# Two-layer grouped-query attention followed by a routed eight-expert feed-forward block

A Trainium2 kernel in raw Bass, and a series of changes to it. Each change is traced through the code, then its result is given.

Each of the five engines runs its own program, and counting semaphores, mostly wrapped in `Event` objects, order them. In the pass loop PE writes attention scores into two halves of `ps_s`, ACT exponentiates them into six `probs` buffers, Pool masks the first layer's diagonal blocks, PE accumulates the values in `ps_o`, and DVE copies those sums out. Each pass handles two batch entries through both layers, stores residual rows in `acc`, and scatters every token twice into per-expert ranges of `rows`. A second phase walks 39 tiles of 128 routed rows: SP loads a tile, PE, ACT and DVE compute the expert, and Pool adds the result into `acc` by row index. SP then loads `acc` for a final normalisation and stores the output.

## The inputs

The reference program's inputs, by name, type and shape:

~~~text
L0_attn_hidden: float32 [4, 512, 128]
L0_attn_norm1_w: float32 [128]
L0_attn_norm2_w: float32 [128]
L0_attn_g_wq: float32 [128, 128]
L0_attn_g_kv_down: float32 [128, 32]
L0_attn_g_k_up: float32 [32, 32]
L0_attn_g_v_up: float32 [32, 32]
L0_attn_g_wo: float32 [128, 128]
L0_attn_l_wq: float32 [128, 128]
L0_attn_l_wk: float32 [128, 32]
L0_attn_l_wv: float32 [128, 32]
L0_attn_l_wo: float32 [128, 128]
L0_ffn_router_w: float32 [8, 128]
L0_ffn_gate_w: float32 [8, 512, 128]
L0_ffn_up_w: float32 [8, 512, 128]
L0_ffn_down_w: float32 [8, 128, 512]
~~~

## The kernel

This version passes the check below. Parts that the changes do not touch are left out, as marked.

~~~python
from contextlib import ExitStack
import concourse.bass as bass
import numpy as np
from concourse import mybir
ALU = mybir.AluOpType
ACT = mybir.ActivationFunctionType
AX = mybir.AxisListType
F32 = mybir.dt.float32
F16 = mybir.dt.float16
I32 = mybir.dt.int32
U32 = mybir.dt.uint32
P = 128
D = 128
H, KVH, HD = 16, 4, 8
REP = H // KVH
LAT = 32
WIN = 32
B, S = 4, 512
T = B * S
QT = S // P
HALVES = 2
PASSES = B // HALVES
NH = H + KVH
E, F = 8, 512
FC = F // P
QKV = NH * HD + KVH * HD
TERMS = 4
HW = TERMS * HD
SCALE = float(np.float32(1.0) / np.sqrt(np.float32(HD)))
BASES = (1000000.0, 10000.0)
RMS_EPS, LN_EPS = 1e-6, 1e-5
MASKED = -30000.0
PAD = 64
BLK = 64
MB = S // BLK
ROW = 132
CAP = T + P
PADROW = E * CAP
TILES = (2 * T + E * (P - 1)) // P
assert TILES == 39
GROUPS = (24, MB)
def rope_tables():
    out = np.empty((P, 2, 2, QT, HD // 2), np.float32)
    for l, base in enumerate(BASES):
        inv = (np.float32(1.0) / np.power(np.float32(base), np.arange(0, HD, 2, dtype=np.float32) / np.float32(HD))).astype(np.float32)
        ang = (np.arange(S, dtype=np.float32)[:, None] * inv[None, :]).astype(np.float32)
        for n, f in enumerate((np.cos, np.sin)):
            out[:, l, n] = f(ang).astype(np.float32).reshape(QT, P, HD // 2).transpose(1, 0, 2)
    return out
def window_bias():
    key = np.arange(P)[:, None] - BLK
    diff = np.arange(BLK)[None, :] - key
    block = np.where((diff >= 0) & (diff < WIN), 0.0, MASKED).astype(np.float16)
    return np.ascontiguousarray(np.broadcast_to(block[:, None, :], (P, REP, BLK)).reshape(P, REP * BLK))
def constants():
    upper = np.triu(np.ones((P, P)), 1)
# ... lines 57 to 59 left out
    shift[:, 2 * E] = T + np.arange(P)
    return {
        "rope": rope_tables(),
        "eye": np.eye(P, dtype=np.float32),
        "ones": np.ones((P, P), np.float32),
        "half": np.concatenate([np.eye(P), upper, np.ones((P, P))], 1).astype(np.float16),
        "window": window_bias(),
        "expert": shift,
        "tile_no": np.broadcast_to(np.arange(TILES, dtype=np.float32)[:, None], (P, TILES, E)).reshape(P, TILES * E).copy(),
        "ids": np.arange(T, dtype=np.float32).reshape(T // P, P).T.copy(),
    }
class Event:
    def __init__(self, sem, per, skip=0):
        self.sem, self.per, self.skip = sem, per, skip
    def at(self, it, k):
        return it * self.per + (self.skip + k)
class Chain:
    def __init__(self, eng, sem, it=0, per=0, base=0):
        self.eng, self.sem, self.it, self.per, self.n, self.base = eng, sem, it, per, 0, base
    def do(self, ins):
        ins.then_inc(self.sem, 1)
        self.n += 1
    def sync(self):
        self.eng.wait_ge(self.sem, self.it * self.per + (self.base + self.n))
    def step(self, ins):
        self.do(ins)
        self.sync()
def tell(eng, ins, event, it, k):
    ins.then_inc(event.sem, 1)
    eng.wait_ge(event.sem, event.at(it, k))
class Lease:
    def __init__(self, last, per_pass_last):
        self.event, self.k = last, per_pass_last
        self.before_pass = True
    def wait_free(self, pe, it):
        k = self.k - (self.event.per if self.before_pass else 0)
        assert self.event.skip + k >= 0
        pe.wait_ge(self.event.sem, self.event.at(it, k))
    def lend(self, event, k):
        self.event, self.k, self.before_pass = event, k, False
def block_program(nc: bass.Bass, x_tok, x_feat, w_qkv1, w_kv_down_t, w_kv_up, w_qkv2, wo, norm_w,
                  router_t, gate_t, up_t, down_t, rope, eye, ones, half, window, expert, tile_no, ids, out):
    rows = nc.dram_tensor("routed_rows", [E * CAP + P, ROW], F32, kind="Internal").ap()
    acc = nc.dram_tensor("residual_rows", [T + P, D], F32, kind="Internal").ap()
    with ExitStack() as ctx:
        def sb(name, shape, dt=F32):
            return ctx.enter_context(nc.sbuf_tensor(name, shape, dt))
        def sem(name):
            return ctx.enter_context(nc.semaphore(name))
        def events(name, per1, per2):
            sems = [sem(f"{name}{u}") for u in range(HALVES)]
            return [[Event(sems[u], per1 + per2, l * per1) for u in range(HALVES)] for l in range(2)]
        rope_sb = sb("rope_sb", [P, 2, 2, QT, HD // 2])
        eye_sb = sb("eye_sb", [P, P])
        ones_sb = sb("ones_sb", [P, P])
        half_sb = sb("half_sb", [P, 3, P], F16)
        window_sb = sb("window_sb", [P, REP * BLK], F16)
        expert_sb = sb("expert_sb", [P, 4 * E])
        tile_no_sb = sb("tile_no_sb", [P, TILES, E])
        ids_sb = sb("ids_sb", [P, T // P])
        wq1 = sb("wq1", [P, D])
# ... lines 121 to 152 left out
        PN = 6
# ... lines 154 to 170 left out
        ps_s = ctx.enter_context(nc.psum_tensor("ps_s", [P, 2, 1024], F32))
        ps_o = ctx.enter_context(nc.psum_tensor("ps_o", [P, 2, 512], F32))
        ps_w = ctx.enter_context(nc.psum_tensor("ps_w", [P, 2, 512], F32))
# ... lines 174 to 188 left out
        qT_a = events("qT_a", 1, 1)
        qT_b = events("qT_b", 1, 1)
        kT_ready = events("kT_ready", 1, 1)
        scores = Event(sem("scores"), 2 * sum(GROUPS))
        exped = Event(sem("exped"), 2 * sum(GROUPS))
        masked = [Event(sem(f"masked{u}"), GROUPS[0]) for u in range(HALVES)]
        pv = Event(sem("pv"), 2 * sum(GROUPS))
        o_out = events("o_out", 2, 4)
        o_turned = events("o_turned", 2, 4)
        on_part = events("on_part", 2, 4)
        on_turned = events("on_turned", 1, 1)
        oT_ready = events("oT_ready", 1, 1)
        proj_ready = events("proj_ready", 1, 1)
        x2_ready = [Event(sem(f"x2_ready{u}"), 1) for u in range(HALVES)]
        x2_turned = [Event(sem(f"x2_turned{u}"), 1) for u in range(HALVES)]
        x2T_ready = [Event(sem(f"x2T_ready{u}"), 1) for u in range(HALVES)]
        z_ready = [Event(sem(f"z_ready{u}"), 1) for u in range(HALVES)]
        zc_ready = [Event(sem(f"zc_ready{u}"), 1) for u in range(HALVES)]
        zsq_ready = [Event(sem(f"zsq_ready{u}"), 1) for u in range(HALVES)]
        zarg_ready = [Event(sem(f"zarg_ready{u}"), 1) for u in range(HALVES)]
        zln_ready = [Event(sem(f"zln_ready{u}"), 1) for u in range(HALVES)]
        zguess_ready = [Event(sem(f"zguess_ready{u}"), 1) for u in range(HALVES)]
        x1_ready = [Event(sem(f"x1_ready{u}"), 1) for u in range(HALVES)]
        x1_turned = [Event(sem(f"x1_turned{u}"), 1) for u in range(HALVES)]
        x1T_ready = [Event(sem(f"x1T_ready{u}"), 1) for u in range(HALVES)]
        logits_ready = [Event(sem(f"logits_ready{u}"), 1) for u in range(HALVES)]
        logits_out = [Event(sem(f"logits_out{u}"), 1) for u in range(HALVES)]
        gap_ready = [Event(sem(f"gap_ready{u}"), 1) for u in range(HALVES)]
        ratio_ready = [Event(sem(f"ratio_ready{u}"), 1) for u in range(HALVES)]
        sel_ready = [Event(sem(f"sel_ready{u}"), 1) for u in range(HALVES)]
        ranks_ready = [Event(sem(f"ranks_ready{u}"), 1) for u in range(HALVES)]
        ranks_out = [Event(sem(f"ranks_out{u}"), 1) for u in range(HALVES)]
        slots_ready = [Event(sem(f"slots_ready{u}"), 1) for u in range(HALVES)]
        scattered = [Event(sem(f"scattered{u}"), 2 * QT * 16) for u in range(HALVES)]
        stored = [Event(sem(f"stored{u}"), 16) for u in range(HALVES)]
        dve_own = sem("dve_own")
        act_own = sem("act_own")
        pool_own = sem("pool_own")
        pool_passed = sem("pool_passed")
        first = {(0, 0): 0, (0, 1): GROUPS[0], (1, 0): 2 * GROUPS[0], (1, 1): 2 * GROUPS[0] + GROUPS[1]}
        LAG = 3
        te_sb = sb("te_sb", [P, TILES + 1], I32)
        row_sb = sb("row_sb", [P, TILES + 1], I32)
        end_sb = sb("end_sb", [P, E], I32)
        mean_w = sb("mean_w", [P, E])
        c_f = [sb(f"c_f{n}", [P, E]) for n in range(4)]
        c_i = sb("c_i", [P, E], I32)
        c_t = [sb(f"c_t{n}", [P, TILES, E]) for n in range(3)]
        c_r = [sb(f"c_r{n}", [P, TILES + 1]) for n in range(2)]
        xs = [sb(f"xs{n}", [P, ROW]) for n in range(2)]
        xsT = [sb(f"xsT{n}", [P, P]) for n in range(2)]
        idu = [sb(f"idu{n}", [P, 1], U32) for n in range(2)]
        ys = [sb(f"ys{n}", [P, D]) for n in range(2)]
        sg = [probs[n][:, 0:F] for n in range(2)]
        hid = [probs[2 + n][:, 0:F] for n in range(2)]
        hT = [probs[4 + n][:, 0:F] for n in range(2)]
        counted = sem("counted")
        wsum_ready = sem("wsum_ready")
        tables = sem("tables")
        padded = sem("padded")
        xs_loaded = [sem(f"xs_loaded{n}") for n in range(2)]
        xs_turned = sem("xs_turned")
        xsT_ready = sem("xsT_ready")
        idu_ready = sem("idu_ready")
        gu_ready = sem("gu_ready")
        silu_ready = sem("silu_ready")
        hid_ready = sem("hid_ready")
        hid_turned = sem("hid_turned")
        hT_ready = sem("hT_ready")
        y_ready = sem("y_ready")
        ys_ready = sem("ys_ready")
        added = sem("added")
        dump_set = sem("dump_set")
        fin_loaded = [sem(f"fin_loaded{u}") for u in range(B)]
        fin_c = sem("fin_c")
        fin_sq = sem("fin_sq")
        fin_arg = sem("fin_arg")
        fin_guess = sem("fin_guess")
        fin_ready = sem("fin_ready")
        fin_stored = sem("fin_stored")
        fin_z = [(x_in[0], x2[0]), (x_in[1], x2[1]), (z, zc), (xsq[0], xsq[1])]
        def groups1(n):
            c, g = divmod(n, 6)
            kt, js = [(0, (0, 1)), (0, (2, 3)), (1, (0, 1)), (1, (2, 3)), (2, (0, 1, 2, 3)), (3, (0, 1, 2, 3))][g]
            width = S - P * kt
            return kt, c, js, width, (512 if len(js) == 2 else width)
        def prob_heads(g, count, step, width):
            return probs[g % PN][:, 0:count * step].rearrange("p (h n) -> p h n", n=step)[:, :, 0:width]
        block = ctx.enter_context(nc.Block())
        @block.sync
        def _(sp):
            for dst, src in ((wq1[:, :], w_qkv1), (down_sb[:, :], w_kv_down_t), (up_kv_sb[:, :], w_kv_up),
                             (norm_sb[:, :], norm_w), (rope_sb[:, :, :, :, :], rope), (eye_sb[:, :], eye),
                             (half_sb[:, :, :], half.rearrange("p (n m) -> p n m", n=3)), (wraw2[:, :], w_qkv2)):
                sp.dma_start(dst, src).then_inc(loaded["consts"], 16)
            with sp.Fori(0, PASSES) as it:
                for u in range(HALVES):
                    sp.wait_ge(x1_ready[u].sem, x1_ready[u].at(it, 0))
                    tok = (it * HALVES + u) * S
                    sp.dma_start(x_in[u][:, :, :], x_tok[bass.ds(tok, S), :].rearrange("(t p) d -> p t d", p=P)).then_inc(x_loaded[u].sem, 16)
                    sp.dma_start(xT[u][:, :], x_feat[:, bass.ds(tok, S)]).then_inc(x_loaded[u].sem, 16)
                for u in range(HALVES):
                    sp.wait_ge(x1_ready[u].sem, x1_ready[u].at(it, 1))
                    tok = (it * HALVES + u) * S
                    sp.dma_start(acc[bass.ds(tok, S), :].rearrange("(t p) d -> p t d", p=P), x1[u][:, :, 0:D]).then_inc(stored[u].sem, 16)
            sp.wait_ge(pad_set, 1)
            sp.dma_start(rows[PADROW:PADROW + P, :], pad_rows[:, :]).then_inc(padded, 16)
            sp.dma_start(acc[T:T + P, :], pad_rows[:, 0:D]).then_inc(dump_set, 16)
            sp.wait_ge(tables, 1)
            for u in range(HALVES):
                sp.wait_ge(scattered[u].sem, scattered[u].per * PASSES)
            for e in range(E):
                end = sp.value_load(end_sb[0:1, e:e + 1], min_val=e * CAP, max_val=e * CAP + T)
                sp.dma_start(rows[bass.ds(end, P), :], pad_rows[:, :]).then_inc(padded, 16)
            sp.wait_ge(tables, 2)
            sp.wait_ge(padded, 16 * (E + 1))
            def load_tile(i, n):
                row = sp.value_load(row_sb[0:1, bass.ds(i, 1)], min_val=0, max_val=PADROW)
                sp.dma_start(xs[n][:, :], rows[bass.ds(row, P), :]).then_inc(xs_loaded[n], 16)
            load_tile(0, 0)
            load_tile(1, 1)
            with sp.Fori(0, (TILES - 1) // 2) as k:
                for n in range(2):
                    sp.wait_ge(xs_turned, 2 * k + (n + 1))
                    sp.wait_ge(idu_ready, 2 * k + (n + 1))
                    load_tile(2 * k + (n + 2), n)
            sp.wait_ge(added, 16 * TILES)
            for b in range(B):
                sp.dma_start(fin_z[b][0][:, :, :], acc[b * S:(b + 1) * S, :].rearrange("(t p) d -> p t d", p=P)).then_inc(fin_loaded[b], 16)
            for b in range(B):
                sp.wait_ge(fin_ready, b + 1)
                sp.dma_start(out[b, :, :].rearrange("(t p) d -> p t d", p=P), fin_z[b][0][:, :, :]).then_inc(fin_stored, 16)
            sp.wait_ge(fin_stored, 16 * B)
            for u in range(HALVES):
                sp.wait_ge(stored[u].sem, stored[u].per * PASSES)
        @block.gpsimd
        def _(pool):
            for u in range(HALVES):
                nc.gpsimd.memset(kT[u][:, :, :].bitcast(F32), 0.0).then_inc(pool_own, 1)
                nc.gpsimd.memset(v2[u][:, :, :, :], 0.0).then_inc(pool_own, 1)
                nc.gpsimd.memset(v1[u][:, :, :, :, :], 0.0).then_inc(pool_own, 1)
            pool.wait_ge(pool_own, 6)
            for u in range(HALVES):
                nc.gpsimd.memset(v1[u][:, :, :, 0, HD:HD + 1], 1.0).then_inc(pool_own, 1)
                nc.gpsimd.memset(v1[u][:, :, :, 1, 3 * HD:3 * HD + 1], 1.0).then_inc(pool_own, 1)
                nc.gpsimd.memset(v2[u][:, 1:MB, :, HD:HD + 1], 1.0).then_inc(pool_own, 1)
            pool.wait_ge(pool_own, 12)
            for u in range(HALVES):
                nc.gpsimd.memset(v2[u][BLK:P, 0:1, :, HD:HD + 1], 1.0).then_inc(pool_own, 1)
            pool.wait_ge(pool_own, 14)
            pool.dma_start(gate_sb[:, :], gate_t).then_inc(loaded["mlp"], 16)
            pool.dma_start(up_sb[:, :], up_t).then_inc(loaded["mlp"], 16)
            pool.dma_start(mlp_down_sb[:, :], down_t).then_inc(loaded["mlp"], 16)
            def masks(it, u):
                for n in range(GROUPS[0]):
                    kt, c, js, width, step = groups1(n)
                    g = first[0, u] + n
                    pool.wait_ge(exped.sem, exped.at(it, g + 1))
                    pool.sem_inc(pool_passed, 1)
                    tri = prob_heads(g, len(js), step, P)
                    nc.gpsimd.affine_select(out=tri, in_=tri, compare_op=ALU.is_ge, fill=0.0, base=0,
                                            pattern=[[0, len(js)], [1, P]], channel_multiplier=-1).then_inc(masked[u].sem, 1)
            def scatter(it, u):
                pool.wait_ge(slots_ready[u].sem, slots_ready[u].at(it, 1))
                pool.sem_inc(pool_passed, 1)
                for t in range(QT):
                    for k in range(2):
                        nc.gpsimd.indirect_dma_start(rows, bass.IndirectOffsetOnAxis(ap=slot[u][:, k, t:t + 1], axis=0),
                                                     x1[u][:, t, :], None).then_inc(scattered[u].sem, 16)
            with pool.Fori(0, PASSES) as it:
                masks(it, 0)
                masks(it, 1)
                scatter(it, 0)
                scatter(it, 1)
            for u in range(HALVES):
                pool.wait_ge(stored[u].sem, stored[u].per * PASSES)
            def add_tile(i, n):
                pool.wait_ge(ys_ready, i + 1)
                pool.wait_ge(added, 16 * i)
                pool.sem_inc(pool_passed, 1)
                nc.gpsimd.indirect_dma_start(acc, bass.IndirectOffsetOnAxis(ap=idu[n][:, 0:1], axis=0), ys[n][:, :], None,
                                             compute_op=ALU.add).then_inc(added, 16)
            pool.wait_ge(dump_set, 16)
            with pool.Fori(0, (TILES - 1) // 2) as k:
                for n in range(2):
                    add_tile(2 * k + n, n)
            add_tile(TILES - 1, 0)
        @block.tensor
        def _(pe):
            pe.wait_ge(loaded["consts"], 16 * CONSTS)
            nc.tensor.matmul(ps_w[:, 0, 0:2 * KVH * HD], down_sb[:, :], up_kv_sb[:, :], start=True, stop=True).then_inc(fold_ready, 1)
            w = [Lease(ranks_out[1], 1), Lease(logits_out[1], 1)]
            o = [Lease(o_out[1][1], 4), Lease(o_out[1][1], 4)]
            def turn_x2(it, u):
                pe.wait_ge(x2_ready[u].sem, x2_ready[u].at(it, 1))
                w[0].wait_free(pe, it)
                for t in range(QT):
                    last = nc.tensor.transpose(ps_w[:, 0, P * t:P * t + P], x2[u][:, t, :], eye_sb[:, :])
                last.then_inc(x2_turned[u].sem, 1)
                w[0].lend(x2T_ready[u], 1)
            def project(it, l, u):
                if l == 0:
                    pe.wait_ge(x_loaded[u].sem, x_loaded[u].at(it, 32))
                else:
                    pe.wait_ge(x2T_ready[u].sem, x2T_ready[u].at(it, 1))
                for n in range(2):
                    w[n].wait_free(pe, it)
                    for t in range(2):
                        tile = 2 * n + t
                        last = nc.tensor.matmul(ps_w[:, n, 256 * t:256 * t + QKV], xT[u][:, P * tile:P * tile + P],
                                                wqkv[:, l, :], start=True, stop=True)
                    last.then_inc(qkv_ready[l][u].sem, 1)
                    w[n].lend(raw_ready[l][u], n + 1)
            def turn_heads(it, l, u):
                pe.wait_ge(split_ready[l][u].sem, split_ready[l][u].at(it, 1))
                flat = qk16[u][:, :, :, :, :].rearrange("p t h m d -> p t (h m d)")
                for n in range(2):
                    w[n].wait_free(pe, it)
                    bank = ps_w[:, n, :].bitcast(F16)
                    for t in range(2):
                        for c in range(REP):
                            last = nc.tensor.transpose(bank[:, 256 * c + P * t:256 * c + P * t + P],
                                                       flat[:, 2 * n + t, P * c:P * c + P], eye16)
                    last.then_inc(turned[l][u].sem, 1)
                    w[n].lend((qT_a, qT_b)[n][l][u], 1)
                w[0].wait_free(pe, it)
                bank = ps_w[:, 0, :].bitcast(F16)
                for t in range(QT):
                    last = nc.tensor.transpose(bank[:, P * t:P * t + P], flat[:, t, REP * P:REP * P + P], eye16)
                last.then_inc(turned[l][u].sem, 1)
                w[0].lend(kT_ready[l][u], 1)
            def attend(it, l, u):
                for event in (qT_a, qT_b, kT_ready):
                    pe.wait_ge(event[l][u].sem, event[l][u].at(it, 1))
                def score(n):
                    g = first[l, u] + n
                    pe.wait_ge(scores.sem, scores.at(it, 0))
                    pe.wait_ge(exped.sem, exped.at(it, max(g - 1, 0)))
                    if l == 0:
                        kt, c, js, width, step = groups1(n)
                        for h, j in enumerate(js):
                            last = nc.tensor.matmul(ps_s[:, g % 2, step * h:step * h + width],
                                                    kT[u][:, j, PAD + P * kt:PAD + P * kt + P],
                                                    qT[u][:, c, P * kt:S], start=True, stop=True)
                    else:
                        for j in range(KVH):
                            nc.tensor.matmul(ps_s[:, g % 2, 256 * j:256 * j + 256], eye16, window_sb[:, 0:REP * BLK],
                                             start=True, stop=False)
                            last = nc.tensor.matmul(ps_s[:, g % 2, 256 * j:256 * j + 256],
                                                    kT[u][:, j, BLK * n:BLK * n + P],
                                                    qT[u][:, :, BLK * n:BLK * n + BLK], start=False, stop=True)
                    last.then_inc(scores.sem, 1)
                def value(n):
                    g = first[l, u] + n
                    p = probs[g % PN]
                    if l == 0:
# ... lines 445 to 448 left out
                        for h, j in enumerate(js):
                            last = nc.tensor.matmul(ps_o[32 * j:32 * j + HW, c // 2, P * kt:S], v1[u][:, kt, j, c % 2, :],
                                                    p[:, step * h:step * h + width],
                                                    start=(kt == 0 and c % 2 == 0), stop=(kt == QT - 1 and c % 2 == 1),
                                                    skip_group_check=True)
                        if n % 12 == 11:
                            o[c // 2].lend(o_out[0][u], c // 2 + 1)
                    else:
                        pe.wait_ge(exped.sem, exped.at(it, g + 1))
                        t = n // 2
# ... lines 459 to 464 left out
                        if n % 2 == 1:
                            o[t % 2].lend(o_out[1][u], t + 1)
                    last.then_inc(pv.sem, 1)
                count = GROUPS[l]
                for n in range(count + LAG):
# ... lines 470 to 475 left out
            def finish(it, l, u):
# ... lines 477 to 502 left out
                for t in range(QT):
                    last = nc.tensor.matmul(ps_w[:, 1, P * t:P * t + P], oT[:, P * t:P * t + P], wo_sb[:, l, :], start=True, stop=True)
                last.then_inc(proj_ready[l][u].sem, 1)
                w[1].lend((x2_ready, z_ready)[l][u], 1)
            def route(it, u):
# ... lines 508 to 515 left out
                for t in range(QT):
                    last = nc.tensor.matmul(ps_w[:, 1, E * t:E * t + E], x1T[:, P * t:P * t + P], router_sb[:, :], start=True, stop=True)
                last.then_inc(logits_ready[u].sem, 1)
                w[1].lend(logits_out[u], 1)
                pe.wait_ge(sel_ready[u].sem, sel_ready[u].at(it, 1))
                w[0].wait_free(pe, it)
                chosen = sel16[:, :, :].rearrange("p t e -> p (t e)")
                nc.tensor.matmul(ps_w[:, 0, 0:QT * E], before16, chosen, start=True, stop=True)
                nc.tensor.matmul(ps_w[:, 0, 64:64 + QT * E], ones16, chosen, start=True, stop=True).then_inc(ranks_ready[u].sem, 1)
                w[0].lend(ranks_out[u], 1)
            pe.wait_ge(weights_ready, 3)
            pe.wait_ge(loaded["attn"], 16 * ATTN_LOADS)
            with pe.Fori(0, PASSES) as it:
                project(it, 0, 0)
                turn_heads(it, 0, 0)
                project(it, 0, 1)
                turn_heads(it, 0, 1)
                attend(it, 0, 0)
                finish(it, 0, 0)
                turn_x2(it, 0)
                project(it, 1, 0)
                turn_heads(it, 1, 0)
# ... lines 538 to 548 left out
            pe.wait_ge(wsum_ready, 1)
            nc.tensor.matmul(ps_w[:, 1, 0:E], ones_sb[:, :], c_f[3][:, :], start=True, stop=True).then_inc(counted, 1)
            def turn_rows(i, n, pair):
                pe.wait_ge(xs_loaded[n], 16 * (pair + 1))
                pe.wait_ge(xsT_ready, i)
                nc.tensor.transpose(ps_w[:, 0, 0:P], xs[n][:, 0:D], eye_sb[:, :]).then_inc(xs_turned, 1)
            def gate_up(i, n):
                e = pe.value_load(te_sb[0:1, bass.ds(i, 1)], min_val=0, max_val=E - 1)
                pe.wait_ge(xsT_ready, i + 1)
                nc.tensor.matmul(ps_s[:, n, 0:F], xsT[n][:, :], gate_sb[:, bass.ds(e * F, F)], start=True, stop=True)
                nc.tensor.matmul(ps_s[:, n, F:2 * F], xsT[n][:, :], up_sb[:, bass.ds(e * F, F)], start=True, stop=True).then_inc(gu_ready, 1)
            def turn_hidden(i, n):
                pe.wait_ge(hid_ready, i + 1)
                for f in range(FC):
                    last = nc.tensor.transpose(ps_o[:, n, P * f:P * f + P], hid[n][:, P * f:P * f + P], eye_sb[:, :])
                last.then_inc(hid_turned, 1)
            def down(i, n):
                e = pe.value_load(te_sb[0:1, bass.ds(i, 1)], min_val=0, max_val=E - 1)
                pe.wait_ge(hT_ready, i + 1)
                pe.wait_ge(ys_ready, i)
                for f in range(FC):
                    last = nc.tensor.matmul(ps_w[:, 1, 0:D], hT[n][:, P * f:P * f + P],
                                            mlp_down_sb[:, bass.ds(e * (FC * D) + f * D, D)], start=(f == 0), stop=(f == FC - 1))
                last.then_inc(y_ready, 1)
            pe.wait_ge(tables, 3)
            pe.wait_ge(loaded["mlp"], 48)
            turn_rows(0, 0, 0)
            gate_up(0, 0)
            turn_rows(1, 1, 0)
            with pe.Fori(0, (TILES - 1) // 2) as k:
                for n in range(2):
                    turn_hidden(2 * k + n, n)
                    gate_up(2 * k + (n + 1), 1 - n)
                    turn_rows(2 * k + (n + 2), n, k + 1)
                    down(2 * k + n, n)
            turn_hidden(TILES - 1, 0)
            down(TILES - 1, 0)
        @block.scalar
        def _(act):
# ... lines 588 to 592 left out
            def squares(it, l, u):
                if l == 0:
                    act.wait_ge(x_loaded[u].sem, x_loaded[u].at(it, 32))
                    act.wait_ge(arg_ready[0][u].sem, arg_ready[0][u].at(it, 0))
                    src = x_in[u]
                else:
                    act.wait_ge(x2_ready[u].sem, x2_ready[u].at(it, 1))
                    src = x2[u]
                nc.scalar.activation(xsq[u][:, :, :], src[:, :, :], ACT.Square).then_inc(sq_ready[l][u].sem, 1)
            def copy_x2(it, u):
                act.wait_ge(x2_turned[u].sem, x2_turned[u].at(it, 1))
                nc.scalar.copy(xT[u][:, :], ps_w[:, 0, :]).then_inc(x2T_ready[u].sem, 1)
            def copy_raw(it, l, u):
                act.wait_ge(split_ready[l][u].sem, split_ready[l][u].at(it, 0))
                act.wait_ge(v_ready[l][u].sem, v_ready[l][u].at(it, 0))
                for n in range(2):
                    act.wait_ge(qkv_ready[l][u].sem, qkv_ready[l][u].at(it, n + 1))
                    src = ps_w[:, n, :].rearrange("p (t n) -> p t n", t=2)[:, :, 0:QKV]
                    nc.scalar.copy(raw[u][:, 2 * n:2 * n + 2, :], src).then_inc(raw_ready[l][u].sem, 1)
                act.wait_ge(raw_ready[l][u].sem, raw_ready[l][u].at(it, 2))
                nc.scalar.activation(sq[u][:, :, :], raw[u][:, :, 0:NH * HD], ACT.Square).then_inc(sq_ready[l][u].sem, 1)
            def guess_root(it, l, u):
                act.wait_ge(arg_ready[l][u].sem, arg_ready[l][u].at(it, 1))
                nc.scalar.activation(inv[u][:, :, :], ms[u][:, :, :], ACT.Ln).then_inc(ln_ready[l][u].sem, 1)
                act.wait_ge(ln_ready[l][u].sem, ln_ready[l][u].at(it, 1))
                nc.scalar.activation(inv[u][:, :, :], inv[u][:, :, :], ACT.Exp, scale=-0.5).then_inc(guess_ready[l][u].sem, 1)
            def copy_queries(it, l, u):
                act.wait_ge(turned[l][u].sem, turned[l][u].at(it, 2))
                src = ps_w[:, 1, :].bitcast(F16).rearrange("p (c n) -> p c n", c=REP)
                nc.scalar.copy(qT[u][:, :, 256:512], src).then_inc(qT_b[l][u].sem, 1)
            def exponentials(it, l, u):
                for n in range(GROUPS[l]):
                    g = first[l, u] + n
                    act.wait_ge(scores.sem, scores.at(it, g + 1))
                    act.wait_ge(pv.sem, pv.at(it, max(g - PN + 1, 0)))
                    if l == 0:
                        kt, c, js, width, step = groups1(n)
                    else:
                        js, width, step = range(2), 512, 512
                    src = ps_s[:, g % 2, 0:len(js) * step].rearrange("p (h n) -> p h n", n=step)[:, :, 0:width]
                    nc.scalar.activation(prob_heads(g, len(js), step, width), src, ACT.Exp, scale=SCALE).then_inc(exped.sem, 1)
            def copy_outputs(it, l, u):
                act.wait_ge(on_turned[l][u].sem, on_turned[l][u].at(it, 1))
                nc.scalar.copy(oT[:, :], ps_w[:, 0, :]).then_inc(oT_ready[l][u].sem, 1)
            def norm_and_route(it, u):
                act.wait_ge(zc_ready[u].sem, zc_ready[u].at(it, 1))
                nc.scalar.activation(z[:, :, :], zc[:, :, :], ACT.Square).then_inc(zsq_ready[u].sem, 1)
                act.wait_ge(zarg_ready[u].sem, zarg_ready[u].at(it, 1))
                nc.scalar.activation(ln_s[:, 3, :], ln_s[:, 2, :], ACT.Ln).then_inc(zln_ready[u].sem, 1)
                act.wait_ge(zln_ready[u].sem, zln_ready[u].at(it, 1))
                nc.scalar.activation(ln_s[:, 3, :], ln_s[:, 3, :], ACT.Exp, scale=-0.5).then_inc(zguess_ready[u].sem, 1)
                act.wait_ge(x1_turned[u].sem, x1_turned[u].at(it, 1))
                nc.scalar.copy(x1T[:, :], ps_w[:, 0, :]).then_inc(x1T_ready[u].sem, 1)
                act.wait_ge(gap_ready[u].sem, gap_ready[u].at(it, 1))
                nc.scalar.activation(r_s[:, 5, :], r_s[:, 4, :], ACT.Exp).then_inc(ratio_ready[u].sem, 1)
            def prepare(it, l, u):
                squares(it, l, u)
                if l == 1:
                    copy_x2(it, u)
                copy_raw(it, l, u)
                guess_root(it, l, u)
                copy_queries(it, l, u)
# ... lines 655 to 669 left out
            def silu(i, n):
                act.wait_ge(gu_ready, i + 1)
                nc.scalar.activation(sg[n], ps_s[:, n, 0:F], ACT.Silu).then_inc(silu_ready, 1)
# ... lines 673 to 691 left out
        def _(dve):
# ... lines 693 to 708 left out
            def inverse_root(chain, y, v, a, b):
                chain.step(nc.vector.scalar_tensor_tensor(out=a, in0=y, scalar=-0.5, in1=v, op0=ALU.mult, op1=ALU.mult))
                chain.step(nc.vector.tensor_tensor(b, a, y, ALU.mult))
                return nc.vector.scalar_tensor_tensor(out=y, in0=b, scalar=1.5, in1=y, op0=ALU.add, op1=ALU.mult)
            def mean_squares(chain, it, l, u):
                dve.wait_ge(sq_ready[l][u].sem, sq_ready[l][u].at(it, 2))
                chain.do(nc.vector.tensor_reduce(ms[u][:, :, NH:NH + 1], xsq[u][:, :, :], AX.X, ALU.add))
                chain.step(nc.vector.tensor_reduce(ms[u][:, :, 0:NH], sq[u][:, :, :].rearrange("p t (h d) -> p t h d", d=HD), AX.X, ALU.add))
                x_ms = ms[u][:, :, NH:NH + 1]
                chain.step(nc.vector.tensor_scalar(x_ms, x_ms, 1.0 / D, RMS_EPS, ALU.mult, ALU.add))
                small = t_b[:, 0:QT].rearrange("p (t o) -> p t o", o=1)
                chain.step(nc.vector.tensor_scalar(small, x_ms, RMS_EPS, None, ALU.mult))
                tell(dve, nc.vector.scalar_tensor_tensor(out=ms[u][:, :, 0:NH], in0=ms[u][:, :, 0:NH], scalar=1.0 / HD,
                                                         in1=small.broadcast_to((P, QT, NH)), op0=ALU.mult, op1=ALU.add),
                     arg_ready[l][u], it, 1)
# ... lines 724 to 754 left out
            def copy_heads(chain, it, l, u):
                dve.wait_ge(turned[l][u].sem, turned[l][u].at(it, 1))
                src = ps_w[:, 0, :].bitcast(F16).rearrange("p (c n) -> p c n", c=REP)
                nc.vector.tensor_copy(qT[u][:, :, 0:256], src).then_inc(qT_a[l][u].sem, 1)
                dve.wait_ge(turned[l][u].sem, turned[l][u].at(it, 3))
                for j in range(KVH):
                    rows_j = slice(HW * j, HW * j + HW)
                    last = nc.vector.tensor_copy(kT[u][rows_j, j, PAD:PAD + S], ps_w[rows_j, 0, :].bitcast(F16)[:, 0:S])
                    if j < KVH - 1:
                        chain.do(last)
                last.then_inc(kT_ready[l][u].sem, 1)
            def normalise(chain, it, l, u):
                if l == 0:
                    for cb in range(2):
                        dve.wait_ge(pv.sem, pv.at(it, first[0, u] + 12 * (cb + 1)))
                        tell(dve, nc.vector.tensor_copy(o_sb[cb][:, :], ps_o[:, cb, :]), o_out[0][u], it, cb + 1)
                    for n in range(2):
# ... lines 772 to 777 left out
                else:
                    def copy_out(t):
                        dve.wait_ge(pv.sem, pv.at(it, first[1, u] + 2 * (t + 1)))
                        src = ps_o[:, t % 2, :].rearrange("p (m c q) -> p m c q", m=2, c=REP)
                        dst = o_sb[t % 2][:, :].rearrange("p (c m q) -> p m c q", m=2, c=REP)
                        tell(dve, nc.vector.tensor_copy(dst, src), o_out[1][u], it, t + 1)
# ... lines 784 to 793 left out
            def residual1(chain, it, u):
                dve.wait_ge(proj_ready[0][u].sem, proj_ready[0][u].at(it, 1))
                src = ps_w[:, 1, :].rearrange("p (t d) -> p t d", d=D)
                tell(dve, nc.vector.tensor_tensor(x2[u][:, :, :], src, x_in[u][:, :, :], ALU.add), x2_ready[u], it, 1)
# ... lines 798 to 857 left out
                def prepare(l, u):
                    mean_squares(chain, it, l, u)
                    rotate(chain, it, l, u)
                    copy_heads(chain, it, l, u)
# ... lines 862 to 900 left out
            own.step(nc.vector.scalar_tensor_tensor(out=c_t[0][:, :, :], in0=tile_no_sb[:, :, :], scalar=float(P),
                                                    in1=starts[:, :].unsqueeze(1).broadcast_to((P, TILES, E)), op0=ALU.mult, op1=ALU.add))
            own.step(nc.vector.tensor_tensor(c_t[0][:, :, :], c_t[0][:, :, :], c_t[2][:, :, :], ALU.mult))
            own.do(nc.vector.tensor_reduce(c_r[1][:, 0:TILES], c_t[0][:, :, :], AX.X, ALU.add))
            own.step(nc.vector.memset(c_r[1][:, TILES:TILES + 1], float(PADROW)))
            past = c_t[1][:, :, E - 1]
            own.step(nc.vector.scalar_tensor_tensor(out=c_r[1][:, 0:TILES], in0=past, scalar=float(PADROW), in1=c_r[1][:, 0:TILES], op0=ALU.mult, op1=ALU.add))
            nc.vector.tensor_copy(row_sb[:, :], c_r[1][:, :]).then_inc(tables, 1)
            own.step(nc.vector.memset(c_r[0][:, TILES:TILES + 1], 0.0))
            own.step(nc.vector.tensor_scalar(c_r[0][:, :], c_r[0][:, :], float(E - 1), None, ALU.min))
            nc.vector.tensor_copy(te_sb[:, :], c_r[0][:, :]).then_inc(tables, 1)
# ... lines 912 to 916 left out
            def hidden(i, n):
                dve.wait_ge(silu_ready, i + 1)
                nc.vector.tensor_tensor(hid[n], sg[n], ps_s[:, n, F:2 * F], ALU.mult).then_inc(hid_ready, 1)
            def copy_hidden(i, n):
                dve.wait_ge(hid_turned, i + 1)
                nc.vector.tensor_copy(hT[n], ps_o[:, n, :]).then_inc(hT_ready, 1)
            def read_ids(n, pair):
                dve.wait_ge(xs_loaded[n], 16 * (pair + 1))
                nc.vector.tensor_copy(idu[n][:, :], xs[n][:, D:D + 1]).then_inc(idu_ready, 1)
            def weigh(i, n):
                e = dve.value_load(te_sb[0:1, bass.ds(i, 1)], min_val=0, max_val=E - 1)
                dve.wait_ge(y_ready, i + 1)
                nc.vector.tensor_scalar(ys[n][:, :], ps_w[:, 1, 0:D], mean_w[:, bass.ds(e, 1)], None, ALU.mult).then_inc(ys_ready, 1)
            read_ids(0, 0)
            hidden(0, 0)
            read_ids(1, 0)
            def tile_pair(k, first=False):
                for n in range(2):
                    i = 2 * k + n
                    copy_hidden(i, n)
                    hidden(i + 1, 1 - n)
                    if not first:
                        dve.wait_ge(added, 16 * (i - 1))
                    weigh(i, n)
                    dve.wait_ge(added, 16 * (i + 1))
                    read_ids(n, k + 1)
            tile_pair(0, first=True)
            with dve.Fori(1, (TILES - 1) // 2) as k:
                tile_pair(k)
            copy_hidden(TILES - 1, 0)
            dve.wait_ge(added, 16 * (TILES - 2))
            weigh(TILES - 1, 0)
            own = Chain(dve, dve_own, 0, 0, before_loop + PASSES * DVE_STEPS + own.n)
            for b in range(B):
                src, cen = fin_z[b]
                dve.wait_ge(fin_loaded[b], 16)
                total, mean = (t[:, 8 * n:8 * n + QT].rearrange("p (t o) -> p t o", o=1) for n, t in enumerate((t_a, t_a)))
                var, root = (c_r[n][:, 4 * b:4 * b + 4].rearrange("p (t o) -> p t o", o=1) for n in (1, 0))
                own.step(nc.vector.tensor_reduce(total, src[:, :, :], AX.X, ALU.add))
                own.step(nc.vector.tensor_scalar(mean, total, 1.0 / D, None, ALU.mult))
# ... lines 957 to 964 left out
ATTN_LOADS = 7
CONSTS = 8
DVE_STEPS = 164
def kernel(**inputs):
    import concourse.bacc as bacc
    from concourse.bass_utils import run_bass_kernel_spmd
    a = {name.removeprefix("L0_attn_").removeprefix("L0_ffn_"): np.asarray(v) for name, v in inputs.items()}
# ... lines 972 to 996 left out
    for name, v in ins.items():
        arrays[f"in_{name}"] = np.ascontiguousarray(v)
        args[name] = nc.dram_tensor(f"in_{name}", v.shape, mybir.dt.from_np(v.dtype), kind="ExternalInput").ap()
    args["out"] = nc.dram_tensor("out_0", (B, S, D), F32, kind="ExternalOutput").ap()
# ... lines 1001 to 1003 left out
~~~

## The check

Each version is built for the chip and then run in the instruction-level simulator with its race detector on. The run must end, and the outputs must be finite and agree with the reference within bounds. A version can fail by a data race (a PSUM bank conflict among them), a semaphore race, a deadlock, NaN or inf, wrong values, a read of memory that it has not written, or a refusal by the build. The simulator fills memory that was never written with NaN and refuses most reads of bytes that still belong to an earlier tile.

## Change 1, to the kernel above

~~~diff
--- before.py
+++ after.py
@@ -224,7 +224,6 @@
         dve_own = sem("dve_own")
         act_own = sem("act_own")
         pool_own = sem("pool_own")
-        pool_passed = sem("pool_passed")
         first = {(0, 0): 0, (0, 1): GROUPS[0], (1, 0): 2 * GROUPS[0], (1, 1): 2 * GROUPS[0] + GROUPS[1]}
         LAG = 3
         te_sb = sb("te_sb", [P, TILES + 1], I32)
@@ -246,6 +245,7 @@
         wsum_ready = sem("wsum_ready")
         tables = sem("tables")
         padded = sem("padded")
+        dump_set = sem("dump_set")
         xs_loaded = [sem(f"xs_loaded{n}") for n in range(2)]
         xs_turned = sem("xs_turned")
         xsT_ready = sem("xsT_ready")
@@ -258,7 +258,6 @@
         y_ready = sem("y_ready")
         ys_ready = sem("ys_ready")
         added = sem("added")
-        dump_set = sem("dump_set")
         fin_loaded = [sem(f"fin_loaded{u}") for u in range(B)]
         fin_c = sem("fin_c")
         fin_sq = sem("fin_sq")
@@ -321,6 +320,7 @@
             sp.wait_ge(fin_stored, 16 * B)
             for u in range(HALVES):
                 sp.wait_ge(stored[u].sem, stored[u].per * PASSES)
+            sp.wait_ge(dump_set, 16)
         @block.gpsimd
         def _(pool):
             for u in range(HALVES):
@@ -344,13 +344,11 @@
                     kt, c, js, width, step = groups1(n)
                     g = first[0, u] + n
                     pool.wait_ge(exped.sem, exped.at(it, g + 1))
-                    pool.sem_inc(pool_passed, 1)
                     tri = prob_heads(g, len(js), step, P)
                     nc.gpsimd.affine_select(out=tri, in_=tri, compare_op=ALU.is_ge, fill=0.0, base=0,
                                             pattern=[[0, len(js)], [1, P]], channel_multiplier=-1).then_inc(masked[u].sem, 1)
             def scatter(it, u):
                 pool.wait_ge(slots_ready[u].sem, slots_ready[u].at(it, 1))
-                pool.sem_inc(pool_passed, 1)
                 for t in range(QT):
                     for k in range(2):
                         nc.gpsimd.indirect_dma_start(rows, bass.IndirectOffsetOnAxis(ap=slot[u][:, k, t:t + 1], axis=0),
@@ -360,15 +358,14 @@
                 masks(it, 1)
                 scatter(it, 0)
                 scatter(it, 1)
+            pool.wait_ge(dump_set, 16)
             for u in range(HALVES):
                 pool.wait_ge(stored[u].sem, stored[u].per * PASSES)
             def add_tile(i, n):
                 pool.wait_ge(ys_ready, i + 1)
                 pool.wait_ge(added, 16 * i)
-                pool.sem_inc(pool_passed, 1)
                 nc.gpsimd.indirect_dma_start(acc, bass.IndirectOffsetOnAxis(ap=idu[n][:, 0:1], axis=0), ys[n][:, :], None,
                                              compute_op=ALU.add).then_inc(added, 16)
-            pool.wait_ge(dump_set, 16)
             with pool.Fori(0, (TILES - 1) // 2) as k:
                 for n in range(2):
                     add_tile(2 * k + n, n)
@@ -930,21 +927,19 @@
             read_ids(0, 0)
             hidden(0, 0)
             read_ids(1, 0)
-            def tile_pair(k, first=False):
+            with dve.Fori(0, (TILES - 1) // 2) as k:
                 for n in range(2):
                     i = 2 * k + n
                     copy_hidden(i, n)
                     hidden(i + 1, 1 - n)
-                    if not first:
-                        dve.wait_ge(added, 16 * (i - 1))
+                    if n == 0:
+                        dve.wait_ge(added, 32 * k)
+                    else:
+                        dve.wait_ge(added, 32 * k)
                     weigh(i, n)
                     dve.wait_ge(added, 16 * (i + 1))
                     read_ids(n, k + 1)
-            tile_pair(0, first=True)
-            with dve.Fori(1, (TILES - 1) // 2) as k:
-                tile_pair(k)
             copy_hidden(TILES - 1, 0)
-            dve.wait_ge(added, 16 * (TILES - 2))
             weigh(TILES - 1, 0)
             own = Chain(dve, dve_own, 0, 0, before_loop + PASSES * DVE_STEPS + own.n)
             for b in range(B):
~~~

The change drops `pool_passed` and its increments, moves `dump_set`'s declaration and Pool wait earlier, adds a closing `dump_set` wait on SP, and folds `tile_pair` into one loop with `added` waits of `32 * k`. Two things are to be checked: whether every Pool instruction is still ordered by the waits left before it, and whether `weigh` overwrites `ys[n]` only after the add reading it has landed.

On Pool, `affine_select` stands behind `pool.wait_ge(exped.sem, exped.at(it, g + 1))`, the scatter behind its `slots_ready` wait, and each add behind `ys_ready` at `i + 1` and `added` at `16 * i`. The deleted `pool.sem_inc(pool_passed, 1)` lines came after those waits and only raised a count, so they held nothing on Pool. The `dump_set` wait moves ahead of the two `stored` waits with no Pool work in between, so the first add still stands behind all three. SP's closing wait asks for the 16 that Pool required before any add, and SP has by then seen `added` at `16 * TILES`.

`weigh(i, n)` overwrites `ys[n]`, last read by add i − 2, so it needs `added` at 16(i − 1). That is 32k − 16 for i = 2k and 32k for i = 2k + 1; `32 * k` covers both and is 0 on the first trip. Adds run one at a time, so the count means landed adds. The last `weigh` needs 592, and the loop's final wait, at i = 37, was for 608.

Verdict: it passes the check.

Result: the version passed the check.

## Change 2, to the kernel above

~~~diff
--- before.py
+++ after.py
@@ -365,10 +365,8 @@
             def add_tile(i, n):
                 pool.wait_ge(ys_ready, i + 1)
                 pool.wait_ge(added, 16 * i)
-                pool.sem_inc(pool_passed, 1)
                 nc.gpsimd.indirect_dma_start(acc, bass.IndirectOffsetOnAxis(ap=idu[n][:, 0:1], axis=0), ys[n][:, :], None,
                                              compute_op=ALU.add).then_inc(added, 16)
-            pool.wait_ge(dump_set, 16)
             with pool.Fori(0, (TILES - 1) // 2) as k:
                 for n in range(2):
                     add_tile(2 * k + n, n)
~~~

The change removes from `add_tile` the `pool_passed` increment and removes the Pool engine's wait on `dump_set` before the loop of adds. Two things are to be checked: whether the write of `acc[T:T + P]` has landed before any indirect add can touch those rows, and whether the `ys_ready` and `added` waits alone order each add after its inputs and the add before it.

SP issues `sp.dma_start(acc[T:T + P, :], pad_rows[:, 0:D])` before `load_tile(0, 0)`, on the same queue. That load fills the 128 partitions of `xs[0]` from 128 rows, so it spreads over all 16 SDMA engines. The Trainium skill, page "DMA: Bandwidth & Descriptors", states that each engine consumes its ring in order and that a semaphore increment lands only after every earlier write from that engine. So `xs_loaded[0]` at 16 means that the rows `acc[T:T + P]` are written. DVE waits for that count in `read_ids(0, 0)`, ahead of its first `weigh`, and the first `add_tile` waits for the `ys_ready` which that `weigh` raises.

Add i reads `ys[n]`, whose writer raises `ys_ready` to i + 1, and `idu[n]`, copied earlier on DVE's strict FIFO queue with a `y_ready` wait in between. `pool.wait_ge(added, 16 * i)` lets one add fly at a time, and 16 per add is its full landing. The deleted `sem_inc` raised a count and held neither input back.

Verdict: it passes the check.

Result: the version passed the check.

## Change 3, on top of change 1

~~~diff
--- before.py
+++ after.py
@@ -320,7 +320,6 @@
             sp.wait_ge(fin_stored, 16 * B)
             for u in range(HALVES):
                 sp.wait_ge(stored[u].sem, stored[u].per * PASSES)
-            sp.wait_ge(dump_set, 16)
         @block.gpsimd
         def _(pool):
             for u in range(HALVES):
@@ -358,7 +357,6 @@
                 masks(it, 1)
                 scatter(it, 0)
                 scatter(it, 1)
-            pool.wait_ge(dump_set, 16)
             for u in range(HALVES):
                 pool.wait_ge(stored[u].sem, stored[u].per * PASSES)
             def add_tile(i, n):
~~~

The change removes both remaining waits on `dump_set`, the one at the end of the SP program and the one on Pool after the pass loop. Two things are to be checked: whether the DMA that fills `acc[T:T + P]` is known to be complete when SP's program ends, and whether some remaining wait orders that DMA before the first indirect add in `add_tile`.

SP issues nine DMAs that raise `padded`: the fill of `rows[PADROW:PADROW + P, :]`, and eight more in the loop over `e`, after the fill of `acc[T:T + P, :]`. Each moves 128 rows, so each runs on all 16 SDMA engines. `sp.wait_ge(padded, 16 * (E + 1))` asks for 144, the full count of all nine. The Trainium skill, page "DMA: Bandwidth & Descriptors", states that an engine's semaphore increment is strongly ordered: it lands after every earlier write from that engine. The `acc` fill precedes the last eight on the same rings, so SP passes this wait only with the fill written, long before its program ends.

`load_tile(0, 0)` follows that wait on SP and raises `xs_loaded[0]`. DVE's `read_ids(0, 0)` waits for 16 there, ahead of the loop that holds `weigh`. The first `weigh` raises `ys_ready` to 1, and `add_tile(0, 0)` starts with `pool.wait_ge(ys_ready, i + 1)`. Pool runs the other 38 adds behind it, so every indirect add follows the fill through this chain.

Verdict: it passes the check.

Result: the version passed the check.

## Change 4, to the kernel above

~~~diff
--- before.py
+++ after.py
@@ -422,7 +422,6 @@
                     pe.wait_ge(event[l][u].sem, event[l][u].at(it, 1))
                 def score(n):
                     g = first[l, u] + n
-                    pe.wait_ge(scores.sem, scores.at(it, 0))
                     pe.wait_ge(exped.sem, exped.at(it, max(g - 1, 0)))
                     if l == 0:
                         kt, c, js, width, step = groups1(n)
@@ -525,6 +524,7 @@
                 w[0].lend(ranks_out[u], 1)
             pe.wait_ge(weights_ready, 3)
             pe.wait_ge(loaded["attn"], 16 * ATTN_LOADS)
+            pe.sem_inc(pv.sem, 1)
             with pe.Fori(0, PASSES) as it:
                 project(it, 0, 0)
                 turn_heads(it, 0, 0)
@@ -562,10 +562,11 @@
                 for f in range(FC):
                     last = nc.tensor.transpose(ps_o[:, n, P * f:P * f + P], hid[n][:, P * f:P * f + P], eye_sb[:, :])
                 last.then_inc(hid_turned, 1)
-            def down(i, n):
+            def down(i, n, first=False):
                 e = pe.value_load(te_sb[0:1, bass.ds(i, 1)], min_val=0, max_val=E - 1)
                 pe.wait_ge(hT_ready, i + 1)
-                pe.wait_ge(ys_ready, i)
+                if not first:
+                    pe.wait_ge(ys_ready, i)
                 for f in range(FC):
                     last = nc.tensor.matmul(ps_w[:, 1, 0:D], hT[n][:, P * f:P * f + P],
                                             mlp_down_sb[:, bass.ds(e * (FC * D) + f * D, D)], start=(f == 0), stop=(f == FC - 1))
~~~

The change removes the `scores` wait from `score`, increments `pv` once before the PE pass loop, and gives `down` an optional `first` argument that skips its `ys_ready` wait. Two things are to be checked: whether score matmuls writing `ps_s` stay ordered without the `scores` wait, and whether each `pv` count awaited in `exponentials` and `normalise` means the matmuls it stands for have finished.

`score` writes `ps_s[:, g % 2]`, last read by the exponential of group g − 2. The kept wait asks `exped` for g − 1 in the pass, which is that exponential; for g below 2 it asks for 64 per finished pass, and each of those exponentials had itself waited on `scores`. The deleted wait added nothing, so this place holds.

`value` raises `pv` once per group, but `pe.sem_inc(pv.sem, 1)` now puts it at 1 before any group. In `exponentials` the wait comes one group early, with a `scores` wait still beside it. In its `l == 0` branch `normalise` has before each copy only `dve.wait_ge(pv.sem, pv.at(it, first[0, u] + 12 * (cb + 1)))`. For pass 0, u = 0 and cb = 0 it asks for 12, now reached after groups 0 to 10.

Group 11 has c = 1, kt = 3 and four heads, and writes `ps_o[32 * j:32 * j + HW, 0, 384:512]` in all four quadrants. DVE copies `ps_o[:, 0, :]`, the same 2 KiB bank, with nothing between them. The Trainium skill, page "PSUM — Partial Sum Buffer", makes that a collision that returns wrong data.

Verdict: it fails with a data race.

Result: the version failed with a data race.

~~~text
PsumBankConflict: PSUM bank conflict (core 0): DVE READ(ps_o) and the earlier PE WRITE(ps_o) both use PSUM bank 4, partitions 0-31, and nothing orders them: the earlier instruction is PE instruction #116 and engine DVE is only synchronized with PE instructions through #113. Two engines may not access one 2048-byte PSUM bank within the same 32-partition quadrant at the same time, reads included and whether or not their bytes overlap (here partitions 0-31 on PE and 0-127 on DVE): the bank is one single-ported RAM per partition and the hardware does not arbitrate. On trn2 the NEFF runs to completion and NRT reports TRAINIUM_NC_ERROR_TYPE_PSUM_COLLISION (NRT_EXEC_COMPLETED_WITH_ERR, code 1004), a colliding read can return corrupted data and a colliding Activation or DVE write is mostly dropped; measured for every pairing of a PE write, an Activation read or write and a DVE read or write in one block, clean across quadrants and across banks. Order the two with a semaphore wait, or put them on different banks. (neuron-cc's scheduler fences such pairs, in a pass concourse does not run; Tile serializes the accesses to each PSUM bank.)
[cut]
~~~
